# A change to a kernel

A Trainium2 kernel in Tile for eight cores. Each change is traced through the code before it is run; then its result is given, and at the end why.

## The reference

~~~python
import numpy as np
import jax
import jax.numpy as jnp
def _softmax(x, axis=-1):
    return jax.nn.softmax(x, axis=axis)
def _gelu(x):
    return jax.nn.gelu(x, approximate=True)
def _silu(x):
    return jax.nn.silu(x)
def _sigmoid(x):
    return jax.nn.sigmoid(x)
def _layernorm(x, axis=-1, eps=1e-05):
    m = jnp.mean(x, axis=axis, keepdims=True)
    v = jnp.var(x, axis=axis, keepdims=True)
    return (x - m) / jnp.sqrt(v + eps)
def _scatter_add(tgt, idx, src, axis=0):
    return tgt.at[idx].add(src)
def _segment_sum(src, seg, n):
    return jax.ops.segment_sum(src, seg, n)
kernel_name = 'mk_adaln_ffn_d1_seqx_r4_6548fc'
def setup_float32(seed: int=0):
    np.random.seed(seed)
    _w = jnp.asarray
    def _rec_inputs():
        import jax
        import jax.numpy as jnp
        _rk = jax.random.key(0)
        x = -0.000125 + 0.9999 * jax.random.normal(jax.random.fold_in(_rk, 1), (2, 1024, 256), jnp.float32)
        _lenS = 1024 - jax.random.randint(jax.random.fold_in(_rk, 7), (2,), 0, max(1, 1024 // 4) + 1, jnp.int32)
        _lenS2 = 1024 - jax.random.randint(jax.random.fold_in(_rk, 8), (2,), 0, max(1, 1024 // 4) + 1, jnp.int32)
        cond_512 = 0.00782532 + 1.00527 * jax.random.normal(jax.random.fold_in(_rk, 11), (2, 128), jnp.float32)
        return (x, cond_512)
    x, cond_512 = _rec_inputs()
    def _L0_cond_setup():
        import jax, jax.numpy as jnp
        import numpy as np
        IN_DIM = 256
        OUT_DIM = 256
        MU_DIM = 128
        K = 30
        key = jax.random.key(0)
        k1, k2, k3, k4, k5 = jax.random.split(key, 5)
        B, S = (16, 512)
        x = jax.random.normal(k1, (B, S, IN_DIM), dtype=jnp.float32)
        mu = jax.random.normal(k2, (B, MU_DIM), dtype=jnp.float32)
        W_dec = jax.random.normal(k3, (MU_DIM, (IN_DIM + 1) * K), dtype=jnp.float32) / np.sqrt(MU_DIM)
        b_dec = jax.random.normal(k4, ((IN_DIM + 1) * K,), dtype=jnp.float32) * 0.01
        V = jax.random.normal(k5, (K, OUT_DIM), dtype=jnp.float32) / np.sqrt(K)
        return {'x': x, 'mu': mu, 'W_dec': W_dec, 'b_dec': b_dec, 'V': V}
    _L0_cond_all = _L0_cond_setup()
    _L0_cond_in = {k: v for k, v in _L0_cond_all.items() if k in ('W_dec', 'b_dec', 'V')}
    del _L0_cond_all
    def _L0_ffn_setup():
        import jax, jax.numpy as jnp
        import numpy as np
        E = 8
        K = 2
        D = 256
        H = 256
        B, T = (2, 256)
        key = jax.random.key(0)
        ks = jax.random.split(key, 6)
        s = 0.02
        return {'x': jax.random.normal(ks[0], (B, T, D), dtype=jnp.float32), 'gate_w': jax.random.normal(ks[1], (E, D), dtype=jnp.float32) * s, 'lb_bias': jnp.zeros((E,), dtype=jnp.float32), 'w1': jax.random.normal(ks[2], (E, H, D), dtype=jnp.float32) * s, 'w2': jax.random.normal(ks[3], (E, D, H), dtype=jnp.float32) * s, 'cfc': jax.random.normal(ks[4], (H, D), dtype=jnp.float32) * s, 'cproj': jax.random.normal(ks[5], (D, H), dtype=jnp.float32) * s}
    _L0_ffn_all = _L0_ffn_setup()
    _L0_ffn_in = {k: v for k, v in _L0_ffn_all.items() if k in ('gate_w', 'lb_bias', 'w1', 'w2', 'cfc', 'cproj')}
    del _L0_ffn_all
    return {'x': x, 'cond_512': cond_512, 'L0_cond_W_dec': _L0_cond_in['W_dec'], 'L0_cond_b_dec': _L0_cond_in['b_dec'], 'L0_cond_V': _L0_cond_in['V'], 'L0_ffn_gate_w': _L0_ffn_in['gate_w'], 'L0_ffn_lb_bias': _L0_ffn_in['lb_bias'], 'L0_ffn_w1': _L0_ffn_in['w1'], 'L0_ffn_w2': _L0_ffn_in['w2'], 'L0_ffn_cfc': _L0_ffn_in['cfc'], 'L0_ffn_cproj': _L0_ffn_in['cproj']}
def reference_float32(x, cond_512, L0_cond_W_dec, L0_cond_b_dec, L0_cond_V, L0_ffn_gate_w, L0_ffn_lb_bias, L0_ffn_w1, L0_ffn_w2, L0_ffn_cfc, L0_ffn_cproj):
    import jax
    import jax.numpy as jnp
    def _L0_cond_ref(x, mu, W_dec, b_dec, V):
        import jax, jax.numpy as jnp
        import numpy as np
        IN_DIM = 256
        OUT_DIM = 256
        MU_DIM = 128
        K = 30
        B = mu.shape[0]
        U = (mu @ W_dec + b_dec).reshape(B, IN_DIM + 1, K)
        param = jnp.einsum('bik,kj->bij', U, V)
        weight = param[:, :-1, :]
        bias = param[:, -1, :]
        out = jnp.einsum('bsd,bde->bse', x, weight)
        out = out + bias[:, None, :]
        return out
    def _L0_ffn_ref(x, gate_w, lb_bias, w1, w2, cfc, cproj):
        import jax, jax.numpy as jnp
        import numpy as np
        E = 8
        K = 2
        D = 256
        H = 256
        B, T = (2, 256)
        Bx, Tx, Dx = x.shape
        logits = jnp.einsum('btd,ed->bte', x, gate_w)
        _, idx = jax.lax.top_k(logits + lb_bias, K)
        sel_logits = jnp.take_along_axis(logits, idx, axis=-1)
        w = jax.nn.sigmoid(sel_logits)
        w = w / (jnp.sum(w, axis=-1, keepdims=True) + 1e-06)
        xf = x.reshape(-1, Dx)
        idxf = idx.reshape(-1, K)
        wf = w.reshape(-1, K)
        onehot = jax.nn.one_hot(idxf, E, dtype=wf.dtype)
        we = jnp.einsum('nke,nk->ne', onehot, wf)
        hidden = jnp.square(jax.nn.relu(jnp.einsum('nd,ehd->neh', xf, w1)))
        expert_out = jnp.einsum('neh,edh->ned', hidden, w2)
        moe_out = jnp.einsum('ned,ne->nd', expert_out, we).reshape(Bx, Tx, Dx)
        sh = jnp.square(jax.nn.relu(jnp.einsum('btd,hd->bth', x, cfc)))
        shared = jnp.einsum('bth,dh->btd', sh, cproj)
        return moe_out + shared
    x = x + _L0_ffn_ref(_L0_cond_ref(x, cond_512, L0_cond_W_dec, L0_cond_b_dec, L0_cond_V), L0_ffn_gate_w, L0_ffn_lb_bias, L0_ffn_w1, L0_ffn_w2, L0_ffn_cfc, L0_ffn_cproj)
    return x
_drawn_inputs = setup_float32
def setup_float32(seed=0):
    import zlib
    import numpy as np
    out = dict(_drawn_inputs(seed))
    spreads = {'L0_ffn_lb_bias': (0.0, 0.294)}
    factors = {'L0_cond_b_dec': 2.934}
    for name, (base, spread) in spreads.items():
        noise = np.random.default_rng([zlib.crc32(name.encode()), seed]).standard_normal(out[name].shape)
        drawn = base * np.exp(spread * noise) if base else spread * noise
        out[name] = jnp.asarray(drawn.astype(out[name].dtype))
    for name, factor in factors.items():
        out[name] = (out[name] * factor).astype(out[name].dtype)
    return out
def setup_inputs():
    return {k: jnp.asarray(v).astype(jnp.bfloat16) for k, v in setup_float32(0).items()}
def reference(**inputs):
    out = reference_float32(**{k: v.astype(jnp.float32) for k, v in inputs.items()})
    return jax.tree.map(lambda v: v.astype(jnp.bfloat16), out)
~~~

## The kernel

This version passes the check below.

~~~python
from concourse import bass, mybir
from concourse.kernels.custom_comms.operand import DstId, remote_transfer
from concourse.libnrt import PhysicalAddress, get_dma_mask_from_physical, logical_to_physical_core_id
F32 = mybir.dt.float32
BF = mybir.dt.bfloat16
ALU = mybir.AluOpType
ACTF = mybir.ActivationFunctionType
POOL = mybir.EngineType.Pool
N_CORES = 8
ALL = ("core_a", "core_b", "hbm")
def input_shard_spec():
    return {
        "x": ("core_a", ("core_b", "hbm"), None),
        "L0_ffn_w1": (ALL, None, None),
        "L0_ffn_w2": (ALL, None, None),
        "L0_ffn_cproj": (ALL, None),
    }
def _phys(arm, rank):
    return logical_to_physical_core_id(arm.logical - arm.logical % N_CORES + rank, arm.node_id_4 & 1, trn_type="TRN2")
def _routes(arm, ranks, per):
    me, taken, found = arm.pa.phys, 0, {}
    todo = [(bin(get_dma_mask_from_physical(me, _phys(arm, d))).count("1"), d) for d in ranks]
    for _, d in sorted(todo):
        ph = _phys(arm, d)
        free = get_dma_mask_from_physical(me, ph) & ~taken
        mask = sum(1 << e for e in [e for e in range(16) if free >> e & 1][:per])
        taken |= mask
        pa = PhysicalAddress.from_phys(ph)
        found[d] = (DstId(rid=pa.rid, pnc=pa.pnc), mask)
    return found
def kernel(tc, ins, outs):
    nc = tc.nc
    x, cond, W, bdec, V = ins["x"], ins["cond_512"], ins["L0_cond_W_dec"], ins["L0_cond_b_dec"], ins["L0_cond_V"]
    gw, lb, w1, w2 = ins["L0_ffn_gate_w"], ins["L0_ffn_lb_bias"], ins["L0_ffn_w1"], ins["L0_ffn_w2"]
    cfc, cproj = ins["L0_ffn_cfc"], ins["L0_ffn_cproj"]
    out = outs[0]
    with tc.sbuf_pool(name="sb", bufs=1) as sb, tc.psum_pool(name="ps", bufs=2) as ps:
        def T(shape, name, dt=BF):
            return sb.tile(shape, dt, name=name)
        Ud = T([128, 2, 64], "Ud")
        Ad = T([128, 2, 256], "Ad")
        wd = T([128, 8, 2, 288], "wd")
        og = T([128, 2, 8, 256], "og")
        pid = nc.sync.partition_id()
        muT = T([128, 2], "muT")
        nc.scalar.dma_start(out=muT[:], in_=cond.rearrange("b m -> m b"))
        Wt = T([128, 960], "Wt")
        nc.sync.dma_start(out=Wt[:], in_=W[:, bass.ds(pid * 960, 960)])
        bd = T([32, 30], "bd")
        nc.sync.dma_start(out=bd[:], in_=bdec[bass.ds(pid * 960, 960)].rearrange("(i k) -> i k", k=30))
        mown = T([128, 1], "mown")
        nc.sync.dma_start(out=mown[:], in_=cond[bass.ds(pid // 4, 1), :].rearrange("b m -> m b"))
        VG = T([40, 256], "VG")
        nc.vector.memset(VG[:], 0.0)
        nc.scalar.dma_start(out=VG[0:30, :], in_=V[:, :])
        nc.scalar.dma_start(out=VG[32:40, :], in_=gw[:, :])
        w2n = T([128, 2, 256], "w2n")
        nc.scalar.dma_start(out=w2n[:], in_=w2[0].rearrange("(t p) h -> p t h", p=128))
        w1n = T([128, 2, 256], "w1n")
        nc.scalar.dma_start(out=w1n[:], in_=w1[0].rearrange("(t p) d -> p t d", p=128))
        cpn = T([32, 256], "cpn")
        nc.scalar.dma_start(out=cpn[:], in_=cproj[:, :])
        xn = T([128, 2, 256], "xn")
        nc.sync.dma_start(out=xn[:], in_=x[0].rearrange("(t p) d -> p t d", p=128))
        cfn = T([128, 2, 256], "cfn")
        nc.sync.dma_start(out=cfn[:], in_=cfc.rearrange("(t p) d -> p t d", p=128))
        Wl = T([128, 30], "Wl")
        nc.sync.dma_start(out=Wl[:], in_=W[:, 7680:7710])
        bdl = T([1, 30], "bdl")
        nc.sync.dma_start(out=bdl[:], in_=bdec[7680:7710].unsqueeze(0))
        lb16 = T([1, 17], "lb16")
        nc.vector.memset(lb16[:], 0.0)
        nc.vector.memset(lb16[:, 16:17], 1e30)
        nc.sync.dma_start(out=lb16[:, 8:16], in_=lb[:].unsqueeze(0))
        ident = T([128, 128], "ident")
        nc.vector.memset(ident[:], 0.0)
        nc.gpsimd.affine_select(out=ident[:], in_=ident[:], pattern=[[-1, 128]], compare_op=ALU.not_equal, fill=1.0, base=0, channel_multiplier=1)
        e30 = T([1, 32], "e30")
        nc.vector.memset(e30[:], 0.0)
        nc.vector.memset(e30[:, 30:31], 1.0)
        ones = T([1, 256], "ones")
        nc.vector.memset(ones[:], 1.0)
        Us = T([32, 8, 2, 32], "Us")
        nc.vector.memset(Us[:], 0.0)
        ub = T([1, 2, 32], "ub")
        nc.vector.memset(ub[:], 0.0)
        nc.vector.memset(ub[:, 0, 30:31], 1.0)
        sg = T([128, 2, 9], "sg", F32)
        nc.vector.memset(sg[:], 1e-6)
        pw = T([128, 2, 10], "pw", F32)
        nc.vector.memset(pw[:], 0.5)
        nc.vector.memset(pw[:, :, 9:10], -0.5)
        warm = T([1, 8], "warm", F32)
        nc.scalar.activation(out=warm[:], in_=ones[:, 0:8], func=ACTF.Sigmoid)
        psU = ps.tile([32, 30, 2], F32, name="psU", tag="m")
        nc.tensor.matmul(psU[:], lhsT=ident[0:32, 0:32], rhs=bd[:].unsqueeze(2).to_broadcast([32, 30, 2]), start=True, stop=False, skip_group_check=True)
        Wv = Wt[:].rearrange("m (i k) -> m i k", k=30)
        for k in range(30):
            nc.tensor.matmul(psU[:, k, :], lhsT=Wv[:, :, k], rhs=muT[:], start=False, stop=(k == 29), skip_group_check=True)
        pv = psU[:].rearrange("i k b -> i b k").unsqueeze(2).to_broadcast([32, 2, 4, 30])
        Uv = Us[:].rearrange("i (b c) h k -> i b c h k", b=2)
        nc.vector.tensor_copy(Uv[:, :, :, 0, 0:30], pv)
        nc.vector.tensor_tensor(out=Uv[:, :, :, 1, 0:30], in0=pv, in1=Uv[:, :, :, 0, 0:30], op=ALU.subtract)
        psV = ps.tile([128, 2, 40], BF, name="psV", tag="m")
        for t in range(2):
            nc.tensor.transpose(psV[:, t, :], VG[:, t * 128:(t + 1) * 128], ident[0:40, 0:40])
        VT = T([128, 2, 40], "VT")
        nc.vector.tensor_copy(VT[:], psV[:])
        def transposed(src, dst, copy, tag, name):
            p = ps.tile([128, 2, 256], BF, name=name, tag=tag)
            for a in range(2):
                for b in range(2):
                    nc.tensor.transpose(p[:, b, a * 128:(a + 1) * 128], src[:, a, b * 128:(b + 1) * 128], ident[:])
            copy(dst, p[:])
        vcopy, acopy = nc.vector.tensor_copy, nc.scalar.copy
        w1T = T([128, 2, 256], "w1T")
        transposed(w1n, w1T[:], vcopy, "t", "pw1")
        psA = ps.tile([32, 256], F32, name="psA", tag="m")
        for t in range(2):
            nc.tensor.matmul(psA[:], lhsT=VT[:, t, 0:32], rhs=w1T[:, t, :], start=(t == 0), stop=(t == 1))
        As = T([32, 256], "As")
        vcopy(As[:], psA[:])
        ws = T([128, 2, 288], "ws")
        p2 = ps.tile([128, 2, 288], BF, name="pw2", tag="t")
        for a in range(2):
            for b in range(2):
                nc.tensor.transpose(p2[:, b, a * 128:(a + 1) * 128], w2n[:, a, b * 128:(b + 1) * 128], ident[:])
        for b in range(2):
            nc.tensor.transpose(p2[:, b, 256:288], cpn[:, b * 128:(b + 1) * 128], ident[0:32, 0:32])
        acopy(ws[:], p2[:])
        with tc.collective(replica_groups=[list(range(8))], shared_outs=[Ud[:], Ad[:], wd[:]], sems=3) as cc:
            i0 = cc.remote_dma_broadcast_einops(
                Ud[:], Us[:].rearrange("i s h k -> i s (h k)"),
                remote_sem=cc.sems[0], rearrange="R (p t) S f -> S (R p) t f", sizes={"t": 2})
            for arm in tc.SwitchCoreId([POOL]):
                r = arm.logical % N_CORES
                routes = _routes(arm, range(N_CORES), 2)
                cc.remote_dma_fused([
                    remote_transfer(dst_ids=[to], dma_engine_mask=mask, remote_sem=cc.sems[1].sem,
                                    src=As[:], dst=Ad[32 * (r % 4):32 * (r % 4) + 32, r // 4, :])
                    for to, mask in routes.values()])
            i2 = cc.remote_dma_broadcast_einops(wd[:], ws[:], remote_sem=cc.sems[2], repeat="R p t f -> S p R t f")
            cc.wait_inc(cc.sems[0], i0, acquire=[Ud[:]])
            cc.wait_inc(cc.sems[1], 16, acquire=[Ad[:]])
            cc.wait_inc(cc.sems[2], i2, acquire=[wd[:]])
        cfT = T([128, 2, 256], "cfT")
        transposed(cfn, cfT[:], vcopy, "t", "pcf")
        psS = ps.tile([32, 256], F32, name="psS", tag="m")
        for t in range(2):
            nc.tensor.matmul(psS[:], lhsT=VT[:, t, 0:32], rhs=cfT[:, t, :], start=(t == 0), stop=(t == 1))
        Ash = T([32, 256], "Ash")
        acopy(Ash[:], psS[:])
        xT = T([128, 2, 256], "xT")
        px = ps.tile([128, 2, 256], BF, name="px", tag="t")
        for a in range(2):
            xv = xn[:, a, :].rearrange("n (p t) -> n t p", t=2)
            for t in range(2):
                nc.tensor.transpose(px[:, t, a * 128:(a + 1) * 128], xv[:, t, :], ident[:])
        acopy(xT[:], px[:])
        psG = ps.tile([32, 17], F32, name="psG", tag="m")
        nc.tensor.matmul(psG[:], lhsT=e30[:], rhs=lb16[:], start=True, stop=False, skip_group_check=True)
        for t in range(2):
            nc.tensor.matmul(psG[:, 0:16], lhsT=VT[:, t, 0:32], rhs=VT[:, t, 32:40].unsqueeze(1).to_broadcast([128, 2, 8]), start=False, stop=(t == 1), skip_group_check=True)
        GT = T([32, 17], "GT", F32)
        vcopy(GT[:], psG[:])
        psb = ps.tile([1, 30], F32, name="psb", tag="m")
        nc.tensor.matmul(psb[:], lhsT=mown[:], rhs=Wl[:], start=True, stop=False)
        nc.tensor.matmul(psb[:], lhsT=ones[:, 0:1], rhs=bdl[:], start=False, stop=True)
        vcopy(ub[:, 0, 0:30], psb[:])
        nc.vector.tensor_tensor(out=ub[:, 1, 0:30], in0=psb[:], in1=ub[:, 0, 0:30], op=ALU.subtract)
        psZ = ps.tile([128, 256], F32, name="psZ", tag="m")
        steps = [(ub[:, h, :], ones[:]) for h in range(2)]
        steps += [(Ud[:, t, h * 32:(h + 1) * 32], xT[:, t, :]) for h in range(2) for t in range(2)]
        for i, (l, m) in enumerate(steps):
            for j in range(4):
                nc.tensor.matmul(psZ[32 * j:32 * j + 32, :], lhsT=l, rhs=m, start=(i == 0), stop=(i == len(steps) - 1), skip_group_check=True, tile_position=(0, 32 * j))
        z = T([128, 256], "z", F32)
        vcopy(z[:], psZ[:])
        zb = T([32, 256], "zb")
        acopy(zb[:], psZ[0:32, :])
        psL = ps.tile([128, 2, 17], F32, name="psL", tag="m")
        for t in range(2):
            nc.tensor.matmul(psL[:, t, :], lhsT=z[0:32, t * 128:(t + 1) * 128], rhs=GT[:], start=True, stop=True)
        nc.scalar.activation(out=sg[:, :, 0:8], in_=psL[:, :, 0:8], func=ACTF.Sigmoid)
        top = T([128, 2, 8], "top", F32)
        wt = T([128, 2, 10], "wt", F32)
        rt = T([128, 2, 10], "rt", F32)
        sx = T([128, 2, 8, 32], "sx")
        for t in range(2):
            nc.vector.max(out=top[:, t, :], in_=psL[:, t, 8:16])
            nc.vector.scalar_tensor_tensor(out=wt[:, t, 0:9], in0=psL[:, t, 8:17], scalar=top[:, t, 1:2], in1=sg[:, t, :], op0=ALU.is_ge, op1=ALU.mult, accum_out=wt[:, t, 9:10])
        nc.gpsimd.tensor_tensor(out=rt[:], in0=wt[:], in1=pw[:], op=ALU.pow)
        for t in range(2):
            nc.vector.tensor_scalar(out=sx[:, t], in0=rt[:, t, 0:8].unsqueeze(2).to_broadcast([128, 8, 32]), scalar1=rt[:, t, 9:10], scalar2=None, op0=ALU.mult)
        psB = ps.tile([128, 2, 256], F32, name="psB", tag="m")
        zs = T([128, 2, 256], "zs")
        for t in range(2):
            sl = slice(t * 128, (t + 1) * 128)
            for g in range(2):
                nc.tensor.matmul(psB[:, g, sl], lhsT=sx[:, t, 4 * g:4 * g + 4, :].rearrange("p j k -> p (j k)"), rhs=ident[:], start=True, stop=True)
            nc.vector.tensor_tensor(out=zs[:, :, sl], in0=psB[:, :, sl], in1=z[:, sl].unsqueeze(1).to_broadcast([128, 2, 128]), op=ALU.mult)
        hsh = T([128, 2, 256], "hsh")
        rsh = T([128, 2, 256], "rsh")
        psh = ps.tile([128, 2, 256], F32, name="psh", tag="t")
        for h in range(2):
            nc.tensor.matmul(psh[:, h, :], lhsT=Ash[:, h * 128:(h + 1) * 128], rhs=zb[:], start=True, stop=True)
        nc.scalar.activation(out=rsh[:], in_=psh[:], func=ACTF.Relu)
        nc.gpsimd.tensor_tensor(out=hsh[:], in0=rsh[:], in1=rsh[:], op=ALU.mult)
        ob = T([128, 2, 256], "ob")
        for t in range(2):
            sl = slice(t * 128, (t + 1) * 128)
            po = ps.tile([128, 256], F32, name=f"po{t}", tag="o")
            nc.tensor.matmul(po[:], lhsT=ident[:], rhs=xn[:, t, :], start=True, stop=False)
            for h in range(2):
                nc.tensor.matmul(po[:], lhsT=hsh[:, h, sl], rhs=wd[:, :, h, 256:288], start=False, stop=False)
            for j in range(4):
                ph = ps.tile([128, 2, 2, 128], F32, name=f"ph{t}{j}", tag="h%d" % (j % 2), bufs=1)
                for g in range(2):
                    for h in range(2):
                        nc.tensor.matmul(ph[:, g, h, :], lhsT=Ad[32 * j:32 * j + 32, g, h * 128:(h + 1) * 128], rhs=zs[32 * j:32 * j + 32, g, sl], start=True, stop=True)
                r = T([128, 2, 2, 128], f"r{t}{j}")
                hd = T([128, 2, 2, 128], f"hd{t}{j}")
                if j % 4 == 3:
                    nc.vector.tensor_scalar(out=r[:], in0=ph[:], scalar1=0.0, scalar2=None, op0=ALU.max)
                else:
                    nc.scalar.activation(out=r[:], in_=ph[:], func=ACTF.Relu)
                (nc.gpsimd if j == 1 else nc.vector).tensor_tensor(out=hd[:], in0=r[:], in1=r[:], op=ALU.mult)
                for g in range(2):
                    for h in range(2):
                        nc.tensor.matmul(po[:], lhsT=hd[:, g, h, :], rhs=wd[:, 4 * g + j, h, 0:256], start=False, stop=(j == 3 and g == 1 and h == 1))
            nc.vector.tensor_copy(ob[:, t, 0:128], po[:, 0:128])
            nc.scalar.copy(ob[:, t, 128:256], po[:, 128:256])
        with tc.collective(replica_groups=[list(range(8))], shared_outs=[og[:]], sems=2) as cc:
            inc = []
            for t in range(2):
                inc.append(cc.remote_dma_broadcast_einops(og[:, t], ob[:, t, :], remote_sem=cc.sems[t], repeat="R p f -> S p R f"))
            for t in range(2):
                cc.wait_inc(cc.sems[t], inc[t], acquire=[og[:, t]])
        for t in range(2):
            for b in range(2):
                nc.sync.dma_start(out=out[b].rearrange("(r t p) d -> t p r d", r=4, p=128)[t], in_=og[:, t, 4 * b:4 * b + 4, :])
~~~

## The check

Each version is built for the chip and then run in the instruction-level simulator with its race detector on. The run must end, and the outputs must be finite and agree with the reference within bounds. A version can fail by a data race, a semaphore race, a deadlock, NaN or inf, wrong values, a read of memory that it has not written, or a refusal by the build. The simulator fills memory that was never written with NaN and refuses most reads of bytes that still belong to an earlier tile. Tile gives a tile its slot at its first write; tiles of one tag take their slots in the order in which the code first writes them, while other ready work may be reordered; a deadlock over slots is found when the kernel is built.

## Change 1, to the kernel above

~~~diff
--- before.py
+++ after.py
@@ -5,7 +5,7 @@
 BF = mybir.dt.bfloat16
 ALU = mybir.AluOpType
 ACTF = mybir.ActivationFunctionType
-POOL = mybir.EngineType.Pool
+ENG = mybir.EngineType
 N_CORES = 8
 ALL = ("core_a", "core_b", "hbm")
 def input_shard_spec():
@@ -17,6 +17,8 @@
     }
 def _phys(arm, rank):
     return logical_to_physical_core_id(arm.logical - arm.logical % N_CORES + rank, arm.node_id_4 & 1, trn_type="TRN2")
+def _engines(arm, src, dst):
+    return get_dma_mask_from_physical(_phys(arm, src), _phys(arm, dst))
 def _routes(arm, ranks, per):
     me, taken, found = arm.pa.phys, 0, {}
     todo = [(bin(get_dma_mask_from_physical(me, _phys(arm, d))).count("1"), d) for d in ranks]
@@ -34,208 +36,259 @@
     gw, lb, w1, w2 = ins["L0_ffn_gate_w"], ins["L0_ffn_lb_bias"], ins["L0_ffn_w1"], ins["L0_ffn_w2"]
     cfc, cproj = ins["L0_ffn_cfc"], ins["L0_ffn_cproj"]
     out = outs[0]
-    with tc.sbuf_pool(name="sb", bufs=1) as sb, tc.psum_pool(name="ps", bufs=2) as ps:
+    with tc.sbuf_pool(name="sb", bufs=1) as sb, tc.psum_pool(name="ps", bufs=1) as ps:
         def T(shape, name, dt=BF):
             return sb.tile(shape, dt, name=name)
-        Ud = T([128, 2, 64], "Ud")
+        def P(shape, name, tag, dt=F32):
+            return ps.tile(shape, dt, name=name, tag=tag)
+        mm, tp = nc.tensor.matmul, nc.tensor.transpose
+        vcopy, acopy = nc.vector.tensor_copy, nc.scalar.copy
+        Ud = T([128, 2, 32], "Ud", F32)
         Ad = T([128, 2, 256], "Ad")
         wd = T([128, 8, 2, 288], "wd")
         og = T([128, 2, 8, 256], "og")
-        pid = nc.sync.partition_id()
+        Wt = T([128, 960], "Wt")
+        mown = T([128, 1], "mown")
         muT = T([128, 2], "muT")
+        V_ = T([30, 256], "V_")
+        gwn = T([8, 256], "gwn")
+        w1n = T([128, 2, 256], "w1n")
+        w2n = T([128, 2, 256], "w2n")
+        cpn = T([32, 256], "cpn")
+        xn = T([128, 2, 256], "xn")
+        cfn = T([128, 2, 256], "cfn")
+        Wl = T([128, 30], "Wl")
+        bdl = T([1, 30], "bdl")
+        bd = T([128, 2, 30], "bd")
+        lb17 = T([1, 17], "lb17")
+        for arm in tc.SwitchCoreId([ENG.SP]):
+            r = arm.logical % N_CORES
+            nc.sync.dma_start(out=Wt[:], in_=W[:, r * 960:(r + 1) * 960])
         nc.scalar.dma_start(out=muT[:], in_=cond.rearrange("b m -> m b"))
-        Wt = T([128, 960], "Wt")
-        nc.sync.dma_start(out=Wt[:], in_=W[:, bass.ds(pid * 960, 960)])
-        bd = T([32, 30], "bd")
-        nc.sync.dma_start(out=bd[:], in_=bdec[bass.ds(pid * 960, 960)].rearrange("(i k) -> i k", k=30))
-        mown = T([128, 1], "mown")
-        nc.sync.dma_start(out=mown[:], in_=cond[bass.ds(pid // 4, 1), :].rearrange("b m -> m b"))
-        VG = T([40, 256], "VG")
-        nc.vector.memset(VG[:], 0.0)
-        nc.scalar.dma_start(out=VG[0:30, :], in_=V[:, :])
-        nc.scalar.dma_start(out=VG[32:40, :], in_=gw[:, :])
-        w2n = T([128, 2, 256], "w2n")
+        nc.sync.dma_start(out=w1n[:], in_=w1[0].rearrange("(t p) d -> p t d", p=128))
+        nc.scalar.dma_start(out=V_[:], in_=V[:, :])
         nc.scalar.dma_start(out=w2n[:], in_=w2[0].rearrange("(t p) h -> p t h", p=128))
-        w1n = T([128, 2, 256], "w1n")
-        nc.scalar.dma_start(out=w1n[:], in_=w1[0].rearrange("(t p) d -> p t d", p=128))
-        cpn = T([32, 256], "cpn")
+        nc.sync.dma_start(out=xn[:], in_=x[0].rearrange("(t p) d -> p t d", p=128))
         nc.scalar.dma_start(out=cpn[:], in_=cproj[:, :])
-        xn = T([128, 2, 256], "xn")
-        nc.sync.dma_start(out=xn[:], in_=x[0].rearrange("(t p) d -> p t d", p=128))
-        cfn = T([128, 2, 256], "cfn")
+        nc.sync.dma_start(out=bd[:], in_=bdec[0:7680].rearrange("(p t k) -> p t k", p=128, t=2))
+        for arm in tc.SwitchCoreId([ENG.SP]):
+            b = arm.logical % N_CORES // 4
+            nc.sync.dma_start(out=mown[:], in_=cond[b:b + 1, :].rearrange("b m -> m b"))
+        nc.scalar.dma_start(out=gwn[:], in_=gw[:, :])
         nc.sync.dma_start(out=cfn[:], in_=cfc.rearrange("(t p) d -> p t d", p=128))
-        Wl = T([128, 30], "Wl")
-        nc.sync.dma_start(out=Wl[:], in_=W[:, 7680:7710])
-        bdl = T([1, 30], "bdl")
-        nc.sync.dma_start(out=bdl[:], in_=bdec[7680:7710].unsqueeze(0))
-        lb16 = T([1, 17], "lb16")
-        nc.vector.memset(lb16[:], 0.0)
-        nc.vector.memset(lb16[:, 16:17], 1e30)
-        nc.sync.dma_start(out=lb16[:, 8:16], in_=lb[:].unsqueeze(0))
         ident = T([128, 128], "ident")
+        dz = T([128, 512], "dz")
+        nc.vector.memset(dz[:], 0.0)
         nc.vector.memset(ident[:], 0.0)
         nc.gpsimd.affine_select(out=ident[:], in_=ident[:], pattern=[[-1, 128]], compare_op=ALU.not_equal, fill=1.0, base=0, channel_multiplier=1)
+        nc.vector.memset(lb17[:], 0.0)
+        nc.vector.memset(lb17[:, 16:17], 1e30)
+        nc.gpsimd.dma_start(out=Wl[:], in_=W[:, 7680:7710])
+        nc.gpsimd.dma_start(out=bdl[:], in_=bdec[7680:7710].unsqueeze(0))
+        nc.gpsimd.dma_start(out=lb17[:, 8:16], in_=lb[:].unsqueeze(0))
         e30 = T([1, 32], "e30")
         nc.vector.memset(e30[:], 0.0)
         nc.vector.memset(e30[:, 30:31], 1.0)
-        ones = T([1, 256], "ones")
-        nc.vector.memset(ones[:], 1.0)
-        Us = T([32, 8, 2, 32], "Us")
-        nc.vector.memset(Us[:], 0.0)
-        ub = T([1, 2, 32], "ub")
-        nc.vector.memset(ub[:], 0.0)
-        nc.vector.memset(ub[:, 0, 30:31], 1.0)
+        one = T([1, 1], "one")
+        nc.vector.memset(one[:], 1.0)
+        Uf = T([128, 8, 32], "Uf", F32)
+        nc.gpsimd.memset(Uf[:], 0.0)
+        Uh = T([128, 2, 4, 32], "Uh")
+        Ul = T([128, 2, 4, 32], "Ul")
+        Ub = T([128, 2, 4, 32], "Ub")
+        nc.gpsimd.memset(Ub[:], 0.0)
+        Wl4 = T([128, 4, 32], "Wl4")
+        nc.vector.memset(Wl4[:], 0.0)
+        bdl4 = T([1, 4, 32], "bdl4")
+        nc.vector.memset(bdl4[:], 0.0)
+        nc.vector.memset(bdl4[:, :, 30:31], 1.0)
+        VT = T([128, 2, 40], "VT")
+        nc.vector.memset(VT[:], 0.0)
         sg = T([128, 2, 9], "sg", F32)
         nc.vector.memset(sg[:], 1e-6)
-        pw = T([128, 2, 10], "pw", F32)
-        nc.vector.memset(pw[:], 0.5)
-        nc.vector.memset(pw[:, :, 9:10], -0.5)
-        warm = T([1, 8], "warm", F32)
-        nc.scalar.activation(out=warm[:], in_=ones[:, 0:8], func=ACTF.Sigmoid)
-        psU = ps.tile([32, 30, 2], F32, name="psU", tag="m")
-        nc.tensor.matmul(psU[:], lhsT=ident[0:32, 0:32], rhs=bd[:].unsqueeze(2).to_broadcast([32, 30, 2]), start=True, stop=False, skip_group_check=True)
-        Wv = Wt[:].rearrange("m (i k) -> m i k", k=30)
-        for k in range(30):
-            nc.tensor.matmul(psU[:, k, :], lhsT=Wv[:, :, k], rhs=muT[:], start=False, stop=(k == 29), skip_group_check=True)
-        pv = psU[:].rearrange("i k b -> i b k").unsqueeze(2).to_broadcast([32, 2, 4, 30])
-        Uv = Us[:].rearrange("i (b c) h k -> i b c h k", b=2)
-        nc.vector.tensor_copy(Uv[:, :, :, 0, 0:30], pv)
-        nc.vector.tensor_tensor(out=Uv[:, :, :, 1, 0:30], in0=pv, in1=Uv[:, :, :, 0, 0:30], op=ALU.subtract)
-        psV = ps.tile([128, 2, 40], BF, name="psV", tag="m")
-        for t in range(2):
-            nc.tensor.transpose(psV[:, t, :], VG[:, t * 128:(t + 1) * 128], ident[0:40, 0:40])
-        VT = T([128, 2, 40], "VT")
-        nc.vector.tensor_copy(VT[:], psV[:])
-        def transposed(src, dst, copy, tag, name):
-            p = ps.tile([128, 2, 256], BF, name=name, tag=tag)
-            for a in range(2):
-                for b in range(2):
-                    nc.tensor.transpose(p[:, b, a * 128:(a + 1) * 128], src[:, a, b * 128:(b + 1) * 128], ident[:])
-            copy(dst, p[:])
-        vcopy, acopy = nc.vector.tensor_copy, nc.scalar.copy
+        warm = T([1, 2], "warm", F32)
+        tiny = T([128, 1], "tiny", F32)
+        nc.vector.memset(tiny[:], 1e-37)
+        po = P([128, 2, 256], "po", "po")
         w1T = T([128, 2, 256], "w1T")
-        transposed(w1n, w1T[:], vcopy, "t", "pw1")
-        psA = ps.tile([32, 256], F32, name="psA", tag="m")
-        for t in range(2):
-            nc.tensor.matmul(psA[:], lhsT=VT[:, t, 0:32], rhs=w1T[:, t, :], start=(t == 0), stop=(t == 1))
         As = T([32, 256], "As")
-        vcopy(As[:], psA[:])
         ws = T([128, 2, 288], "ws")
-        p2 = ps.tile([128, 2, 288], BF, name="pw2", tag="t")
-        for a in range(2):
-            for b in range(2):
-                nc.tensor.transpose(p2[:, b, a * 128:(a + 1) * 128], w2n[:, a, b * 128:(b + 1) * 128], ident[:])
-        for b in range(2):
-            nc.tensor.transpose(p2[:, b, 256:288], cpn[:, b * 128:(b + 1) * 128], ident[0:32, 0:32])
-        acopy(ws[:], p2[:])
-        with tc.collective(replica_groups=[list(range(8))], shared_outs=[Ud[:], Ad[:], wd[:]], sems=3) as cc:
-            i0 = cc.remote_dma_broadcast_einops(
-                Ud[:], Us[:].rearrange("i s h k -> i s (h k)"),
-                remote_sem=cc.sems[0], rearrange="R (p t) S f -> S (R p) t f", sizes={"t": 2})
-            for arm in tc.SwitchCoreId([POOL]):
-                r = arm.logical % N_CORES
-                routes = _routes(arm, range(N_CORES), 2)
-                cc.remote_dma_fused([
-                    remote_transfer(dst_ids=[to], dma_engine_mask=mask, remote_sem=cc.sems[1].sem,
-                                    src=As[:], dst=Ad[32 * (r % 4):32 * (r % 4) + 32, r // 4, :])
-                    for to, mask in routes.values()])
-            i2 = cc.remote_dma_broadcast_einops(wd[:], ws[:], remote_sem=cc.sems[2], repeat="R p t f -> S p R t f")
-            cc.wait_inc(cc.sems[0], i0, acquire=[Ud[:]])
-            cc.wait_inc(cc.sems[1], 16, acquire=[Ad[:]])
-            cc.wait_inc(cc.sems[2], i2, acquire=[wd[:]])
+        xT = T([128, 2, 256], "xT")
         cfT = T([128, 2, 256], "cfT")
-        transposed(cfn, cfT[:], vcopy, "t", "pcf")
-        psS = ps.tile([32, 256], F32, name="psS", tag="m")
-        for t in range(2):
-            nc.tensor.matmul(psS[:], lhsT=VT[:, t, 0:32], rhs=cfT[:, t, :], start=(t == 0), stop=(t == 1))
         Ash = T([32, 256], "Ash")
-        acopy(Ash[:], psS[:])
-        xT = T([128, 2, 256], "xT")
-        px = ps.tile([128, 2, 256], BF, name="px", tag="t")
-        for a in range(2):
-            xv = xn[:, a, :].rearrange("n (p t) -> n t p", t=2)
-            for t in range(2):
-                nc.tensor.transpose(px[:, t, a * 128:(a + 1) * 128], xv[:, t, :], ident[:])
-        acopy(xT[:], px[:])
-        psG = ps.tile([32, 17], F32, name="psG", tag="m")
-        nc.tensor.matmul(psG[:], lhsT=e30[:], rhs=lb16[:], start=True, stop=False, skip_group_check=True)
-        for t in range(2):
-            nc.tensor.matmul(psG[:, 0:16], lhsT=VT[:, t, 0:32], rhs=VT[:, t, 32:40].unsqueeze(1).to_broadcast([128, 2, 8]), start=False, stop=(t == 1), skip_group_check=True)
         GT = T([32, 17], "GT", F32)
-        vcopy(GT[:], psG[:])
-        psb = ps.tile([1, 30], F32, name="psb", tag="m")
-        nc.tensor.matmul(psb[:], lhsT=mown[:], rhs=Wl[:], start=True, stop=False)
-        nc.tensor.matmul(psb[:], lhsT=ones[:, 0:1], rhs=bdl[:], start=False, stop=True)
-        vcopy(ub[:, 0, 0:30], psb[:])
-        nc.vector.tensor_tensor(out=ub[:, 1, 0:30], in0=psb[:], in1=ub[:, 0, 0:30], op=ALU.subtract)
-        psZ = ps.tile([128, 256], F32, name="psZ", tag="m")
-        steps = [(ub[:, h, :], ones[:]) for h in range(2)]
-        steps += [(Ud[:, t, h * 32:(h + 1) * 32], xT[:, t, :]) for h in range(2) for t in range(2)]
-        for i, (l, m) in enumerate(steps):
-            for j in range(4):
-                nc.tensor.matmul(psZ[32 * j:32 * j + 32, :], lhsT=l, rhs=m, start=(i == 0), stop=(i == len(steps) - 1), skip_group_check=True, tile_position=(0, 32 * j))
+        ubc = T([128, 1], "ubc", F32)
         z = T([128, 256], "z", F32)
-        vcopy(z[:], psZ[:])
         zb = T([32, 256], "zb")
-        acopy(zb[:], psZ[0:32, :])
-        psL = ps.tile([128, 2, 17], F32, name="psL", tag="m")
-        for t in range(2):
-            nc.tensor.matmul(psL[:, t, :], lhsT=z[0:32, t * 128:(t + 1) * 128], rhs=GT[:], start=True, stop=True)
-        nc.scalar.activation(out=sg[:, :, 0:8], in_=psL[:, :, 0:8], func=ACTF.Sigmoid)
+        E = T([128, 2, 8], "E", F32)
+        pe = T([128, 2, 8], "pe", F32)
         top = T([128, 2, 8], "top", F32)
         wt = T([128, 2, 10], "wt", F32)
-        rt = T([128, 2, 10], "rt", F32)
+        rd = T([128, 2, 1], "rd", F32)
+        lw = T([128, 2, 8], "lw", F32)
         sx = T([128, 2, 8, 32], "sx")
-        for t in range(2):
-            nc.vector.max(out=top[:, t, :], in_=psL[:, t, 8:16])
-            nc.vector.scalar_tensor_tensor(out=wt[:, t, 0:9], in0=psL[:, t, 8:17], scalar=top[:, t, 1:2], in1=sg[:, t, :], op0=ALU.is_ge, op1=ALU.mult, accum_out=wt[:, t, 9:10])
-        nc.gpsimd.tensor_tensor(out=rt[:], in0=wt[:], in1=pw[:], op=ALU.pow)
-        for t in range(2):
-            nc.vector.tensor_scalar(out=sx[:, t], in0=rt[:, t, 0:8].unsqueeze(2).to_broadcast([128, 8, 32]), scalar1=rt[:, t, 9:10], scalar2=None, op0=ALU.mult)
-        psB = ps.tile([128, 2, 256], F32, name="psB", tag="m")
         zs = T([128, 2, 256], "zs")
-        for t in range(2):
-            sl = slice(t * 128, (t + 1) * 128)
-            for g in range(2):
-                nc.tensor.matmul(psB[:, g, sl], lhsT=sx[:, t, 4 * g:4 * g + 4, :].rearrange("p j k -> p (j k)"), rhs=ident[:], start=True, stop=True)
-            nc.vector.tensor_tensor(out=zs[:, :, sl], in0=psB[:, :, sl], in1=z[:, sl].unsqueeze(1).to_broadcast([128, 2, 128]), op=ALU.mult)
+        rsh = T([128, 2, 256], "rsh")
         hsh = T([128, 2, 256], "hsh")
-        rsh = T([128, 2, 256], "rsh")
-        psh = ps.tile([128, 2, 256], F32, name="psh", tag="t")
-        for h in range(2):
-            nc.tensor.matmul(psh[:, h, :], lhsT=Ash[:, h * 128:(h + 1) * 128], rhs=zb[:], start=True, stop=True)
-        nc.scalar.activation(out=rsh[:], in_=psh[:], func=ACTF.Relu)
-        nc.gpsimd.tensor_tensor(out=hsh[:], in0=rsh[:], in1=rsh[:], op=ALU.mult)
         ob = T([128, 2, 256], "ob")
-        for t in range(2):
-            sl = slice(t * 128, (t + 1) * 128)
-            po = ps.tile([128, 256], F32, name=f"po{t}", tag="o")
-            nc.tensor.matmul(po[:], lhsT=ident[:], rhs=xn[:, t, :], start=True, stop=False)
+        mu32 = T([128, 2, 16], "mu32")
+        with tc.manual_schedule(engines={ENG.PE, ENG.DVE, ENG.Activation}):
+            def dummy(n, name, cols=512):
+                p = P([128, 512], name, "h3")
+                for _ in range(n):
+                    mm(p[:, 0:cols], lhsT=dz[:, 0:128], rhs=dz[:, 0:cols], start=True, stop=True)
+            def transposed(dst, src, sizes=(128, 128)):
+                for a in range(2):
+                    for b in range(2):
+                        tp(dst[:, b, a * 128:(a + 1) * 128], src[:, a, b * 128:(b + 1) * 128], ident[:])
+            nc.scalar.activation(out=warm[:, 0:1], in_=one[:], func=ACTF.Ln)
+            dummy(4, "d0")
+            vcopy(mu32[:], muT[:].unsqueeze(2).to_broadcast([128, 2, 16]))
+            psU = P([128, 8, 30], "psU", "m1")
+            for j in range(4):
+                mm(psU[32 * j:32 * j + 32].rearrange("p i k -> p (i k)"), lhsT=mu32[:].rearrange("m b c -> m (b c)"), rhs=Wt[:, 240 * j:240 * j + 240], start=True, stop=True, tile_position=(0, 32 * j))
+            vcopy(Uf[:, 0:4, 0:30], psU[:, 0:4, :])
+            acopy(Uf[:, 4:8, 0:30], psU[:, 4:8, :])
+            psV = P([128, 2, 40], "psV", "m0", BF)
+            for t in range(2):
+                tp(psV[:, t, 0:30], V_[:, t * 128:(t + 1) * 128], ident[0:30, 0:30])
+            vcopy(VT[:, :, 0:30], psV[:, :, 0:30])
+            pw1 = P([128, 2, 256], "pw1", "h0", BF)
+            transposed(pw1, w1n)
+            vcopy(w1T[:, 0], pw1[:, 0])
+            acopy(w1T[:, 1], pw1[:, 1])
+            p2 = P([128, 2, 288], "pw2", "h1", BF)
+            transposed(p2, w2n)
+            psA = P([32, 256], "psA", "m0")
+            for t in range(2):
+                mm(psA[:], lhsT=VT[:, t, 0:32], rhs=w1T[:, t, :], start=(t == 0), stop=(t == 1))
+            acopy(As[:], psA[:])
+            for b in range(2):
+                tp(p2[:, b, 256:288], cpn[:, b * 128:(b + 1) * 128], ident[0:32, 0:32])
+            vcopy(ws[:, 0], p2[:, 0])
+            acopy(ws[:, 1], p2[:, 1])
+            with tc.collective(replica_groups=[list(range(8))], shared_outs=[Ud[:], Ad[:], wd[:]], sems=3) as cc:
+                i0 = cc.remote_dma_broadcast_einops(
+                    Ud[:], Uf[0::4],
+                    remote_sem=cc.sems[0], rearrange="R (j s) (p t) k -> s (R j p) t k", sizes={"t": 2, "j": 4})
+                for arm in tc.SwitchCoreId([ENG.Pool]):
+                    r = arm.logical % N_CORES
+                    routes = _routes(arm, range(N_CORES), 2)
+                    cc.remote_dma_fused([
+                        remote_transfer(dst_ids=[to], dma_engine_mask=mask, remote_sem=cc.sems[1].sem,
+                                        src=As[:], dst=Ad[32 * (r % 4):32 * (r % 4) + 32, r // 4, :])
+                        for to, mask in routes.values()])
+                i2 = cc.remote_dma_broadcast_einops(wd[:], ws[:], remote_sem=cc.sems[2], repeat="R p t f -> S p R t f")
+                cc.wait_inc(cc.sems[0], i0, acquire=[Ud[:]])
+                cc.wait_inc(cc.sems[1], 16, acquire=[Ad[:]])
+                cc.wait_inc(cc.sems[2], i2, acquire=[wd[:]])
+            px = P([128, 2, 256], "px", "h2", BF)
+            for a in range(2):
+                xv = xn[:, a, :].rearrange("n (p t) -> n t p", t=2)
+                for t in range(2):
+                    tp(px[:, t, a * 128:(a + 1) * 128], xv[:, t, :], ident[:])
+            vcopy(xT[:], px[:])
+            vcopy(Ub[:, :, :, 0:30], bd[:].unsqueeze(2).to_broadcast([128, 2, 4, 30]))
+            vcopy(Wl4[:, :, 0:30], Wl[:].unsqueeze(1).to_broadcast([128, 4, 30]))
+            vcopy(bdl4[:, :, 0:30], bdl[:].unsqueeze(1).to_broadcast([1, 4, 30]))
+            psg = P([128, 2, 8], "psg", "m0", BF)
+            for t in range(2):
+                tp(psg[:, t, :], gwn[:, t * 128:(t + 1) * 128], ident[0:8, 0:8])
+            vcopy(VT[:, :, 32:40], psg[:])
+            mm(po[:].rearrange("n t d -> n (t d)"), lhsT=ident[:], rhs=xn[:].rearrange("n t d -> n (t d)"), start=True, stop=False, skip_group_check=True)
+            psub = P([128, 1], "psub", "m1")
+            mm(psub[:], lhsT=Wl4[:].rearrange("m j k -> m (j k)"), rhs=mown[:], start=True, stop=False)
+            mm(psub[:], lhsT=bdl4[:].rearrange("m j k -> m (j k)"), rhs=one[:], start=False, stop=True)
+            vcopy(ubc[:], psub[:])
+            psG = P([32, 17], "psG", "m0")
+            mm(psG[:], lhsT=e30[:], rhs=lb17[:], start=True, stop=False, skip_group_check=True)
+            for t in range(2):
+                mm(psG[:, 0:16], lhsT=VT[:, t, 0:32], rhs=VT[:, t, 32:40].unsqueeze(1).to_broadcast([128, 2, 8]), start=False, stop=(t == 1), skip_group_check=True)
+            vcopy(GT[:], psG[:])
+            pcf = P([128, 2, 256], "pcf", "h0", BF)
+            transposed(pcf, cfn)
+            vcopy(cfT[:, 0], pcf[:, 0])
+            acopy(cfT[:, 1], pcf[:, 1])
+            psZ = P([128, 256], "psZ", "h1")
+            for t in range(2):
+                mm(psZ[:], lhsT=Ub[:, t].rearrange("m j k -> m (j k)"), rhs=xT[:, t, :], start=(t == 0), stop=False)
+            wide = lambda t: Ud[:, t:t + 1, :].to_broadcast([128, 4, 32]) if False else Ud[:, t, :].unsqueeze(1).to_broadcast([128, 4, 32])
+            vcopy(Uh[:, 0], wide(0))
+            acopy(Uh[:, 1], wide(1))
+            for t in range(2):
+                nc.vector.tensor_tensor(out=Ul[:, t], in0=wide(t), in1=Uh[:, t], op=ALU.subtract)
+            for i, u in enumerate((Uh, Ul)):
+                for t in range(2):
+                    mm(psZ[:], lhsT=u[:, t].rearrange("m j k -> m (j k)"), rhs=xT[:, t, :], start=False, stop=(i == 1 and t == 1))
+            nc.vector.tensor_scalar(out=z[:, 0:128], in0=psZ[:, 0:128], scalar1=ubc[:], scalar2=None, op0=ALU.add)
+            nc.scalar.activation(out=z[:, 128:256], in_=psZ[:, 128:256], func=ACTF.Identity, bias=ubc[:])
+            nc.gpsimd.tensor_copy(zb[:], z[0:32, :])
+            psL = P([128, 2, 17], "psL", "m1")
+            for t in range(2):
+                mm(psL[:, t, :], lhsT=z[0:32, t * 128:(t + 1) * 128], rhs=GT[:], start=True, stop=True)
+            psS = P([32, 256], "psS", "m0")
+            for t in range(2):
+                mm(psS[:], lhsT=VT[:, t, 0:32], rhs=cfT[:, t, :], start=(t == 0), stop=(t == 1))
+            nc.scalar.activation(out=E[:], in_=psL[:, :, 0:8], func=ACTF.Exp, scale=-1.0)
+            acopy(Ash[:], psS[:])
+            for t in range(2):
+                nc.vector.max(out=top[:, t, :], in_=psL[:, t, 8:16])
+            nc.vector.tensor_scalar(out=pe[:], in0=E[:], scalar1=3e38, scalar2=1.0, op0=ALU.min, op1=ALU.add)
+            nc.vector.reciprocal(out=sg[:, :, 0:8], in_=pe[:])
+            for t in range(2):
+                nc.vector.scalar_tensor_tensor(out=wt[:, t, 0:9], in0=psL[:, t, 8:17], scalar=top[:, t, 1:2], in1=sg[:, t, :], op0=ALU.is_ge, op1=ALU.mult, accum_out=wt[:, t, 9:10])
+            nc.vector.reciprocal(out=rd[:], in_=wt[:, :, 9:10])
+            for t in range(2):
+                nc.scalar.activation(out=lw[:, t, :], in_=wt[:, t, 0:8], func=ACTF.Ln, scale=rd[:, t, :], bias=tiny[:])
+                nc.scalar.activation(out=sx[:, t], in_=lw[:, t, :].unsqueeze(2).to_broadcast([128, 8, 32]), func=ACTF.Exp, scale=0.5)
+            psB = P([128, 2, 256], "psB", "h0")
+            for t in range(2):
+                sl = slice(t * 128, (t + 1) * 128)
+                for g in range(2):
+                    mm(psB[:, g, sl], lhsT=sx[:, t, 4 * g:4 * g + 4, :].rearrange("p j k -> p (j k)"), rhs=ident[:], start=True, stop=True)
+                nc.vector.tensor_tensor(out=zs[:, :, sl], in0=psB[:, :, sl], in1=z[:, sl].unsqueeze(1).to_broadcast([128, 2, 128]), op=ALU.mult)
+            psh = P([128, 2, 256], "psh", "h2")
             for h in range(2):
-                nc.tensor.matmul(po[:], lhsT=hsh[:, h, sl], rhs=wd[:, :, h, 256:288], start=False, stop=False)
-            for j in range(4):
-                ph = ps.tile([128, 2, 2, 128], F32, name=f"ph{t}{j}", tag="h%d" % (j % 2), bufs=1)
+                mm(psh[:, h, :], lhsT=Ash[:, h * 128:(h + 1) * 128], rhs=zb[:], start=True, stop=True)
+            nc.scalar.activation(out=rsh[:], in_=psh[:], func=ACTF.Relu)
+            nc.gpsimd.tensor_tensor(out=hsh[:], in0=rsh[:], in1=rsh[:], op=ALU.mult)
+            tags = ["h3", "h1", "m0", "m1"], ["h0", "h2", "h3", "h1"]
+            for t in range(2):
+                sl = slice(t * 128, (t + 1) * 128)
+                ph = [P([128, 2, 2, 128], f"ph{t}{j}", tags[t][j]) for j in range(4)]
                 for g in range(2):
                     for h in range(2):
-                        nc.tensor.matmul(ph[:, g, h, :], lhsT=Ad[32 * j:32 * j + 32, g, h * 128:(h + 1) * 128], rhs=zs[32 * j:32 * j + 32, g, sl], start=True, stop=True)
-                r = T([128, 2, 2, 128], f"r{t}{j}")
-                hd = T([128, 2, 2, 128], f"hd{t}{j}")
-                if j % 4 == 3:
-                    nc.vector.tensor_scalar(out=r[:], in0=ph[:], scalar1=0.0, scalar2=None, op0=ALU.max)
-                else:
-                    nc.scalar.activation(out=r[:], in_=ph[:], func=ACTF.Relu)
-                (nc.gpsimd if j == 1 else nc.vector).tensor_tensor(out=hd[:], in0=r[:], in1=r[:], op=ALU.mult)
-                for g in range(2):
-                    for h in range(2):
-                        nc.tensor.matmul(po[:], lhsT=hd[:, g, h, :], rhs=wd[:, 4 * g + j, h, 0:256], start=False, stop=(j == 3 and g == 1 and h == 1))
-            nc.vector.tensor_copy(ob[:, t, 0:128], po[:, 0:128])
-            nc.scalar.copy(ob[:, t, 128:256], po[:, 128:256])
+                        for j in range(4):
+                            mm(ph[j][:, g, h, :], lhsT=Ad[32 * j:32 * j + 32, g, h * 128:(h + 1) * 128], rhs=zs[32 * j:32 * j + 32, g, sl], start=True, stop=True)
+                hds = []
+                for j in range(4):
+                    r = T([128, 2, 2, 128], f"r{t}{j}")
+                    hd = T([128, 2, 2, 128], f"hd{t}{j}")
+                    if (t, j) in ((0, 1), (1, 2)):
+                        nc.vector.tensor_scalar(out=r[:], in0=ph[j][:], scalar1=0.0, scalar2=None, op0=ALU.max)
+                    else:
+                        nc.scalar.activation(out=r[:], in_=ph[j][:], func=ACTF.Relu)
+                    hds.append((r, hd))
+                for j in range(4):
+                    r, hd = hds[j]
+                    nc.vector.tensor_tensor(out=hd[:], in0=r[:], in1=r[:], op=ALU.mult)
+                for j in range(4):
+                    hd = hds[j][1]
+                    for g in range(2):
+                        for h in range(2):
+                            mm(po[:, t, :], lhsT=hd[:, g, h, :], rhs=wd[:, 4 * g + j, h, 0:256], start=False, stop=False, skip_group_check=True)
+                for h in range(2):
+                    mm(po[:, t, :], lhsT=hsh[:, h, sl], rhs=wd[:, :, h, 256:288], start=False, stop=(h == 1), skip_group_check=True)
+                vcopy(ob[:, t, 0:128], po[:, t, 0:128])
+                acopy(ob[:, t, 128:256], po[:, t, 128:256])
         with tc.collective(replica_groups=[list(range(8))], shared_outs=[og[:]], sems=2) as cc:
-            inc = []
-            for t in range(2):
-                inc.append(cc.remote_dma_broadcast_einops(og[:, t], ob[:, t, :], remote_sem=cc.sems[t], repeat="R p f -> S p R f"))
-            for t in range(2):
-                cc.wait_inc(cc.sems[t], inc[t], acquire=[og[:, t]])
-        for t in range(2):
-            for b in range(2):
-                nc.sync.dma_start(out=out[b].rearrange("(r t p) d -> t p r d", r=4, p=128)[t], in_=og[:, t, 4 * b:4 * b + 4, :])
+            for arm in tc.SwitchCoreId([ENG.Pool, ENG.SP]):
+                r = arm.logical % N_CORES
+                pa = PhysicalAddress.from_phys(_phys(arm, 0))
+                for t in range(2):
+                    cc.remote_dma(og[:, t, r, :], ob[:, t, :], remote_sem=cc.sems[t], pid=pa.pnc, routing_id=pa.rid, dma_engine_mask=_engines(arm, r, 0))
+                if r == 0:
+                    total = sum(bin(_engines(arm, s, 0)).count("1") for s in range(N_CORES))
+                    for t in range(2):
+                        cc.wait_inc(cc.sems[t], total, acquire=[og[:, t]])
+                        nc.sync.dma_start(out=out.rearrange("b (r t p) d -> t p (b r) d", r=4, p=128)[t], in_=og[:, t])
~~~

### Trace

1. The diff in order.
 - `POOL` becomes `ENG`; `_engines` gives the DMA mask from source to destination.
 - PSUM pool: `bufs=1`, tags po, h0–h3, m0, m1. `Ud` becomes F32 `[128,2,32]`.
 - Loads: per-core slices under `SwitchCoreId([ENG.SP])`; `VG` split into `V_` and `gwn`; bias data loaded whole in `bd`; some loads move to gpsimd.
 - Constants: `dz`, `one`, `Uf`, `Ub`, `Wl4`, `bdl4`, `tiny`.
 - Body under `manual_schedule` for PE, DVE and Activation. U is exchanged in F32 from `Uf[0::4]`.
 - Sigmoid becomes Exp plus reciprocal; pow becomes Ln and Exp; `po` holds both t in one bank.
 - The last exchange goes only to core 0, which alone stores `out`.

2. PSUM space. Seven tags, one slot each. The largest tiles (`po`, `psh`, `psB`, `ph`, `d0`) hold 512 F32 = 2048 B, one bank. Seven of eight banks are used.

3. Can the slot order deadlock? Tenants per tag in code order:
 - h0: pw1, pcf, psB, ph10. h1: pw2, psZ, ph01, ph13. h2: px, psh, ph11. h3: d0, ph00, ph12.
 - m0: psV, psA, psg, psG, psS, ph02. m1: psU, psub, psL, ph03.
 Tightest handovers: psG is read by `vcopy(GT[:], psG[:])` before psS is written; psL's last reader, `scalar_tensor_tensor`, precedes ph03; psB's last `zs` product precedes ph10; ph00 is read into r00 before ph12 is written in t=1. Each last reader is earlier in the code than the next first write, and three engines keep code order, so every wait points backwards. No cycle.

4. U layout. `mu32` gives 32 stationary columns 16b+c. For j=0, W columns 0:240 land on partitions 0–31; for j=3, columns 720:960 on 96–127. So `Uf[32j+16b+c, ii]` is local row i=8j+ii. `Uf[0::4]` keeps 32 partitions at index 8j+4b+c', split `(j s)` with s=4b+c', so destination s gets batch s//4. Destination partition is 16R+4j+p, slot t; twice that plus t is 32R+8j+2p+t, the global i. `xT` uses d=2p+t, so they agree. Columns 30 and 31 are zero from the gpsimd memset; 0:30 come from the two halves of psU. All bytes are written.

5. Is the partition step legal? The Trainium skill's SBUF page limits a compute operand to a one-row step; `Uf[0::4]` is used only by the DMA helper. Its DMA page warns that a non-leading dim stepping partitions mis-addresses. Here the destination `(R j p)` is 16 consecutive partitions per source while the source has four partitions with p inside. The earlier string had source `(p t)` against destination p, a partition split on the other side. How the helper cuts descriptors is not printed. No printed line makes a wrong address, but some doubt stays.

6. Bias rows. `Ub` is b_dec at i=2p+t, exact bf16. psub = `Wl4`ᵀ·mown + `bdl4`ᵀ·one; column 30 gives 1.0, column 31 gives 0. So z row 30 is 1 and GT row 30 carries lb17, including 1e30 in column 16. `Uh` plus `Ul` splits the F32 U in two bf16 parts, as the former hi/lo did. psZ starts with t=0 of Ub and stops with the last Ul; no other matmul enters bank h1 between.

7. Unwritten reads? `VT` is zeroed, then 0:30 from psV and 32:40 from psg, before psG. psA and psS read 0:32 only. bf16 transposes write 30, 8, 32 or 128 elements at starts 0, 80, 16, 512+576b and, for the 128-element ones, 512b+256a or 576b+256a bytes: even counts on 4-byte words. `lb17` 8:16 is loaded over its memset. `wt` 0:9 and 9 are written before `rd`. Each is covered.

8. Routing values. E=exp(-logit), capped at 3e38, plus 1, reciprocal: sigmoid. The accumulator column sums two weights and 1e-6. For a selected expert Ln(w/sum) halved and exponentiated is sqrt(w/sum). For an unselected one Ln(1e-37) is about -85.2, and exp(-42.6) about 3e-19, which is nothing beside the others. 1e-37 is a normal F32. Ranges stay finite; relu squared restores w/sum.

9. Does `po` lose its sum? The identity matmul with start covers all 512 columns of bank po and sets every bit. All later ones use start=False: t=0 into columns 0:256, t=1 into 256:512. No second start clears the bank. The reads of `po[:, 0]` are followed by t=1 writes to the same bank from PE; bank-level dependencies within a tensor order them.

10. Row tiles. The loop now interleaves j=0..3 for each g,h, with weights at partitions 32j. The skill's PSUM page warns of different row tiles in one bank; `ph[j]` has its own tag: h3,h1,m0,m1, then h0,h2,h3,h1. Four banks at once; h3 and h1 recur only after their readers. Closed by the `tags` line.

11. Operands. gpsimd reads z, rsh and memsets: SBUF only. `scalar_tensor_tensor` has one PSUM tensor. DVE and ACT share psU, psZ and po banks on disjoint columns; the tracker serialises two engines per bank. F32 minus bf16 in `Ul` starts both at partition 0. Legal.

12. First exchange semaphores. sems[0] and sems[2] use the helper's counts; sems[1] gets 8 sources × 2 engines = 16. Sends depend on Uf, As and ws, none of which needs remote data, so no core waits for remote data before sending.

13. Last exchange. Source r sends t=0 and t=1 with mask popcount n(r). `total` sums n(s) over 0..7; each sem takes one transfer per source, one increment per engine as in the 16 above. Separate sems keep t apart. Slot `og[:, t, r, :]` is distinct per source; core 0's acquire precedes its store. `(b r)` merges, since 4×256 rows = 1024, so 4b+r matches `og`.

14. Does only core 0 storing leave output unwritten? Under `if r == 0` cores 1–7 write nothing to `out`, where each formerly wrote all of it. Core 0 holds all eight shards and writes all 2×1024 rows. Whether the check reads other cores' copies is not printed, so no fault can be derived.

15. Weighing. Values, slots, banks and counts close. The riskiest accesses are the core-0-only store and the partition-split exchange; for the store, `total` with the acquire of `og[:, t]` closes order and `(b r)` closes coverage on core 0. A pass is expected, with residual risk of NaN in the other cores' output.

Verdict before the run: it passes the check (chance of passing: 69 in 100).

### Result

The version passed the check.

## Why change 1 passed

A near version produced NaN or inf:

~~~text
concourse.bass_interp.WorkerFailure: Worker process crashed during simulation: 1 (exit code 1), 2 (exit code 1), 3 (exit code 1), 4 (exit code 1), 5 (exit code 1), 6 (exit code 1), 7 (exit code 1)
Worker 1 raised bass_rust.NonfiniteError: dt.float32@wt_1200_set:[[20, 128], [1, 8]]_acted has 768 nonfinite elements, 75%
(The other workers' errors are in this exception's `raised`, and on stderr.)
~~~

From that version to this one:

~~~diff
--- before.py
+++ after.py
@@ -108,4 +108,6 @@
         nc.vector.memset(sg[:], 1e-6)
         warm = T([1, 2], "warm", F32)
+        tiny = T([128, 1], "tiny", F32)
+        nc.vector.memset(tiny[:], 1e-37)
         po = P([128, 2, 256], "po", "po")
         w1T = T([128, 2, 256], "w1T")
@@ -238,5 +240,5 @@
             nc.vector.reciprocal(out=rd[:], in_=wt[:, :, 9:10])
             for t in range(2):
-                nc.scalar.activation(out=lw[:, t, :], in_=wt[:, t, 0:8], func=ACTF.Ln, scale=rd[:, t, :])
+                nc.scalar.activation(out=lw[:, t, :], in_=wt[:, t, 0:8], func=ACTF.Ln, scale=rd[:, t, :], bias=tiny[:])
                 nc.scalar.activation(out=sx[:, t], in_=lw[:, t, :].unsqueeze(2).to_broadcast([128, 8, 32]), func=ACTF.Exp, scale=0.5)
             psB = P([128, 2, 256], "psB", "h0")
~~~

The place most likely to break is the new square root of the routing weights. `scalar_tensor_tensor` with `is_ge` and `mult` leaves exactly 0 in `wt` for every expert below the second-largest score, so six of the eight entries in each row are zero when there are no ties. The change then takes `Ln` of `wt[:, t, 0:8]` times `rd`. The former kernel used `ALU.pow` with 0.5, which took no logarithm.

`bias=tiny[:]`, filled by `nc.vector.memset(tiny[:], 1e-37)`, enters inside the function, since ACTIVATE computes func(scale * in + bias), as the Trainium skill's ScalarE page states. An unselected expert therefore gives Ln(1e-37), about -85.2, and half of that through `Exp` gives about 3e-19. A selected ratio is unaffected at F32 precision.

The near version differs only in lacking this tile and this operand. Its message names the activated read of `wt` with pattern `[[20, 128], [1, 8]]`: one t of `wt`, with row 20 = 2×10. It has 128×8 = 1024 elements; 768 are nonfinite, 75%, six of eight entries a row on average, so Ln(0). The deciding rule comes from the message: a nonfinite intermediate fails, although the same skill page says exp maps -Inf to 0.

The trace in hindsight. The forecast was right. Step 8 decided it: it followed the unselected zero through `bias=tiny[:]` to Ln(1e-37), about -85.2, and to exp(-42.6), about 3e-19; both recompute. Step 15 ranked other accesses as riskier, while the near version broke at the line of step 8.



Step 5 rested on the helper's descriptor cutting, which is not printed; the pass settles that doubt for the simulator's addresses and values, not for a chip. Step 14 left open whether the check reads other cores' copies of `out`; the pass shows that a store by core 0 alone satisfies this check.

To carry over. When a power or square root is rewritten as Ln followed by Exp, check whether the input can be exactly zero, here through a mask product, and whether a positive bias enters before the Ln, because this check rejects a nonfinite intermediate even where a later Exp would map it to 0.
